# A change to a kernel

A Trainium2 kernel in raw Bass. Each change is traced through the code before it is run; then its result is given, and at the end why.

## The inputs

From the reference program:

~~~python
kernel_name = 'mk_decoder_postln_d1_seqx_r8_06e968'
~~~

The reference program's inputs, by name, type and shape:

~~~text
x: float32 [128, 64, 128]
ctx_512: float32 [128, 64, 64]
itok_BxS2xS_0_7: int32 [128, 64, 64]
L0_attn_Wq: float32 [128, 128]
L0_attn_bq: float32 [128]
L0_attn_Wk: float32 [128, 128]
L0_attn_bk: float32 [128]
L0_attn_Wv: float32 [128, 128]
L0_attn_bv: float32 [128]
L0_attn_Wo: float32 [128, 128]
L0_attn_bo: float32 [128]
L0_xattn_proj_in: float32 [8, 256, 128]
L0_xattn_proj_out: float32 [8, 128, 256]
L0_ffn_W: float32 [8, 128, 128]
L0_ffn_b: float32 [8, 128]
L0_ffn_logits: float32 [8]
L0_ffn_u: float32 [8]
~~~

## The kernel

This version passes the check below. Parts that the changes do not touch are left out, as marked.

~~~python
from contextlib import ExitStack
import concourse.bass as bass
import numpy as np
from concourse import mybir
F32 = mybir.dt.float32
F32R = mybir.dt.float32r
F16 = mybir.dt.float16
BF16 = mybir.dt.bfloat16
I32 = mybir.dt.int32
ALU = mybir.AluOpType
ACT = mybir.ActivationFunctionType
AX = mybir.AxisListType
P = 128
B, L, D = 128, 64, 128
H, HD = 16, 8
E, DH = 8, 256
K = 64
NOPS = 8
BLK = 512
NB = B * L // BLK
NT = BLK // P
NC = E * DH // P
NG, HG = 4, 4
TERM = HG * HD
ROWS = 3 * TERM
MROWS = ROWS + 2
MAXSCALE = 256.0
VC = 2 * 2 * (HD + 1)
EPS = 1e-5
SCALE = float(1.0 / np.sqrt(HD))
SLOTS = NC
ROWSLEN = D + 2 * NOPS
FIRST = 2 * D + 2 + HG
REST = 3 * D + 1 + H + E + NOPS
HB, HP = 2, 4
GROWS = 3 * 32
ROWS_SLOT = 2
PICK_SLOTS = {0: (0,), 1: (1,), 2: (2,), 4: (3,), 5: (4,), 6: (5,), 7: (6,), 8: (7,)}
TREE_SLOTS = {9: (0,), 10: (1, 2), 11: (3,), 12: (4,)}
SPLIT_SLOT = 14
GATE_SLOTS = {3: (0,), 4: (1,), 5: (2,), 7: (3,), 9: (4,), 11: (5,), 12: (6,), 13: (7,)}
KHEAD_SLOTS = {c: (c - 1,) for c in range(1, 9)}
QHEAD_SLOTS = {5: (0, 1), 7: (2, 3), 10: (4,), 11: (5,), 12: (6,), 13: (7,)}
SCORE_SLOTS = {9: (0,), 10: (1,), 11: (2,), 12: (3,), 13: (4,), 14: (5, 6), 15: (7,)}
MAX_SLOTS = {10: (0,), 11: (1,), 12: (2,), 13: (3,), 14: (4, 5), 15: (6, 7)}
LOGIT_SLOTS = {2: (0, 1), 4: (2, 3), 6: (4, 5), 8: (6, 7)}
WEIGH_SLOTS = {3: 0, 5: 1, 7: 2, 9: 3}
NORM_SLOTS = {4: 0, 6: 1, 8: 2, 10: 3}
K_SLOT, Q_SLOT, V_SLOT = 9, 11, 3
class Step:
    def __init__(self, t, i, u):
        self.t, self.i, self.u = t, i, u
        fixed = isinstance(t, int)
        self.queries = not fixed or 0 <= t + 3 < NB
        self.project = not fixed or 0 <= t + 2 < NB
        self.attend = not fixed or 0 <= t + 1 < NB
        self.experts = not fixed or 0 <= t < NB
        self.finish = not fixed or 0 <= t - 1 < NB
        self.qb, self.qu, self.qh = t + 3, 1 - u, i + 1 + u
        self.pb, self.pu, self.ph = t + 2, u, i + 1
        self.ab, self.au, self.ah = t + 1, 1 - u, i + u
        self.eb, self.eu = t, u
        self.fb, self.fu, self.fh = t - 1, 1 - u, i - 1 + u
def pipeline(eng, run, setup=None):
    for t in range(-3, 3):
        run(Step(t, t // 2, t % 2))
        if t == -3 and setup:
            setup()
    with eng.Fori(1, NB // 2 - 2) as i:
        run(Step(2 * i + 1, i, 1))
        run(Step(2 * i + 2, i + 1, 0))
    for t in range(NB - 3, NB + 1):
        run(Step(t, t // 2, t % 2))
def need(eng, sem, value):
    if isinstance(value, int) and value <= 0:
        return
    eng.wait_ge(sem, value)
def decoder_layer(nc, x_tok, x_t, gate_w, gate_e, first_c, rest_c, rows_c, w_in, w_out, ffn_w, ffn_b, out):
    ctx = ExitStack()
    with ctx:
        def sb(name, shape, dt=F32):
            return ctx.enter_context(nc.sbuf_tensor(name, shape, dt))
        def sem(name):
            return ctx.enter_context(nc.semaphore(name))
        first = sb("first", [P, FIRST])
        rest = sb("rest", [P, REST])
# ... lines 87 to 89 left out
        headmask = first[:, 2 * D + 2:2 * D + 2 + HG]
# ... lines 91 to 115 left out
        k_stack = sb("k_stack", [P, 2, NG, BLK], F16)
        k_heads = sb("k_heads", [P, NG, HG, BLK], F16)
        q_heads = sb("q_heads", [P, NG, HG, BLK], F16)
# ... lines 119 to 131 left out
        gates = sb("gates", [P, 2, E, BLK])
# ... lines 133 to 149 left out
        def bank(name, cols=512):
            return ctx.enter_context(nc.psum_tensor(name, [P, cols], F32))
# ... lines 152 to 156 left out
        ps_gate = bank("ps_gate")
        s_first, s_rest, s_rows, s_ffw = sem("s_first"), sem("s_rest"), sem("s_rows"), sem("s_ffw")
        s_raw = [sem(f"s_raw{n}") for n in range(4)]
        s_set = sem("s_set")
        s_seta = sem("s_seta")
        s_setp = sem("s_setp")
        s_sett = sem("s_sett")
        ld_xt = [sem("ld_xt0"), sem("ld_xt1")]
        ld_xtok = [sem("ld_xtok0"), sem("ld_xtok1")]
        ld_gate = [sem("ld_gate0"), sem("ld_gate1")]
        pe_q, pe_k, pe_v = sem("pe_q"), sem("pe_k"), sem("pe_v")
        qh_done, ql_done, kh_done, kl_done = sem("qh_done"), sem("ql_done"), sem("kh_done"), sem("kl_done")
        vals_done = sem("vals_done")
        kstack_in, qstack_in = sem("kstack_in"), sem("qstack_in")
        kheads_done, qheads_done = sem("kheads_done"), sem("qheads_done")
        pe_score = sem("pe_score")
        max_done = sem("max_done")
        pe_maxt = sem("pe_maxt")
        mh_done, ml_done = sem("mh_done"), sem("ml_done")
        max_in = sem("max_in")
        pe_logit = sem("pe_logit")
        exp_done = sem("exp_done")
        pe_pv = sem("pe_pv")
        rden_done = sem("rden_done")
# ... lines 181 to 199 left out
        pe_hid, hid_done, pe_moe = sem("pe_hid"), sem("hid_done"), sem("pe_moe")
        high_done = sem("high_done")
        low_even, low_odd = sem("low_even"), sem("low_odd")
        moe_done, pe_moet = sem("moe_done"), sem("pe_moet")
        pe_x2t, x2t_done, x2b_done, pe_ffn = sem("pe_x2t"), sem("x2t_done"), sem("x2b_done"), sem("pe_ffn")
        stored = sem("stored")
        WH = NC * P // 2
        ffw_all = gates[:, 0, :, 0:D]
        ffb_all = gates[:, 1, :, 0:D]
        w_raw = q_heads[:, 0:2, :, :].rearrange("p n h c -> p n (h c)").bitcast(F32)
        x2, y = ln_x[:, 1, :, :], ln_x[:, 2, :, :]
        vals_v = vals[:].rearrange("p u j m (h b x) -> p u j b h m x", h=2, b=2)
        block = ctx.enter_context(nc.Block())
        @block.sync
        def _(sp):
            sp.dma_start(first[:], first_c).then_inc(s_first, 16)
            sp.dma_start(xt[:, 0, :], x_t[0]).then_inc(ld_xt[0], 16)
            sp.dma_start(gw[:, 0, :, :], gate_w[0]).then_inc(ld_gate[0], 16)
            sp.dma_start(ge[:, 0, :, :], gate_e[0]).then_inc(ld_gate[0], 16)
            sp.dma_start(xt[:, 1, :], x_t[1]).then_inc(ld_xt[1], 16)
            sp.dma_start(rest[:], rest_c).then_inc(s_rest, 16)
            def more_setup():
                for n in range(2):
                    sp.dma_start(w_raw[:, n, :], w_in[:, WH * n:WH * (n + 1)]).then_inc(s_raw[n], 16)
                sp.dma_start(gw[:, 1, :, :], gate_w[1]).then_inc(ld_gate[1], 16)
                sp.dma_start(ge[:, 1, :, :], gate_e[1]).then_inc(ld_gate[1], 16)
                sp.dma_start(rows[:], rows_c.broadcast_to([P, ROWSLEN])).then_inc(s_rows, 16)
                for b in range(2):
                    sp.dma_start(xtok[:, b, :, :], x_tok[b]).then_inc(ld_xtok[b], 16)
                for n in range(2):
                    need(sp, s_set, n + 1)
                    sp.dma_start(w_raw[:, n, :], w_out[:, WH * n:WH * (n + 1)]).then_inc(s_raw[2 + n], 16)
                sp.dma_start(ffw_all, ffn_w).then_inc(s_ffw, 16)
                sp.dma_start(ffb_all, ffn_b.broadcast_to([P, NOPS, D])).then_inc(s_ffw, 16)
            def step(s):
                if s.attend:
                    need(sp, ml_done, s.ab + 1)
                    for n, src in enumerate((mh, ml)):
                        sp.dma_start(q_heads[ROWS + n:ROWS + n + 1, :, :, :].rearrange("o g h c -> o (g h) c"),
                                     src[:, :]).then_inc(max_in, 16)
                fixed = isinstance(s.t, int)
                if not fixed or 2 <= s.t + 3 < NB:
                    need(sp, pe_v, s.pb)
                    sp.dma_start(xt[:, s.au, :], x_t[s.t + 3]).then_inc(ld_xt[s.au], 16)
                    need(sp, picked_done, E * s.pb)
                    sp.dma_start(gw[:, s.au, :, :], gate_w[s.t + 3]).then_inc(ld_gate[s.au], 16)
                    sp.dma_start(ge[:, s.au, :, :], gate_e[s.t + 3]).then_inc(ld_gate[s.au], 16)
                if not fixed or 2 <= s.t + 2 < NB:
                    need(sp, ln_sum[0], s.ab)
                    sp.dma_start(xtok[:, s.u, :, :], x_tok[s.t + 2]).then_inc(ld_xtok[s.u], 16)
                if s.queries:
                    need(sp, kl_done, s.qb + 1)
                    for n, src in enumerate((kh, kh, kl)):
                        for g in range(NG):
                            sp.dma_start(k_stack[TERM * n:TERM * (n + 1), s.qu, g, :],
                                         src[TERM * g:TERM * (g + 1), :]).then_inc(kstack_in, 16)
                if s.queries:
                    need(sp, ql_done, s.qb + 1)
                    for n, src in enumerate((qh, ql, qh)):
                        for g in range(NG):
                            sp.dma_start(q_stack[TERM * n:TERM * (n + 1), s.qu, g, :],
                                         src[TERM * g:TERM * (g + 1), :]).then_inc(qstack_in, 16)
                if s.finish:
                    need(sp, ln_out[2], s.fb + 1)
                    sp.dma_start(out[s.fb], y).then_inc(stored, 16)
            pipeline(sp, step, more_setup)
            sp.wait_ge(stored, 16 * NB)
        @block.gpsimd
        def _(pool):
            nc.gpsimd.memset(minus_half[:], -0.5).then_inc(s_setp, 1)
            nc.gpsimd.memset(vals[:], 0.0).then_inc(s_setp, 1)
            nc.gpsimd.memset(gate_parts[:], 0.0).then_inc(s_setp, 1)
            pool.wait_ge(s_setp, 3)
            def rstd(n, b):
                need(pool, ln_eps[n], b + 1)
                nc.gpsimd.tensor_tensor(ln_rs[:, n, :], ln_ve[:, n, :], minus_half[:], ALU.pow).then_inc(ln_rstd[n], 1)
            def pick_expert(s, e):
                nc.gpsimd.tensor_scalar(picked[:, e, :, :], ge[:, s.pu, :, :], float(e), None, ALU.is_equal).then_inc(eq_done, 1)
                need(pool, eq_done, E * s.pb + e + 1)
                nc.gpsimd.tensor_tensor(picked[:, e, :, :], picked[:, e, :, :], gw[:, s.pu, :, :], ALU.mult).then_inc(picked_done, 1)
            def sum_gates(s, n):
                if n == 0:
                    need(pool, picked_done, E * (s.pb + 1))
                else:
                    need(pool, tree_done, 5 * s.pb + n)
                pk = picked[:].rearrange("p e j k -> p (e j) k")
                w = K // 2 >> n
                nc.gpsimd.tensor_tensor(pk[:, :, 0:w], pk[:, :, 0:w], pk[:, :, w:2 * w], ALU.add).then_inc(tree_done, 1)
            def split_gates(s):
# ... lines 289 to 296 left out
                need(pool, rest_done, 4 * s.pb + 2)
                nc.gpsimd.tensor_tensor(parts[1], gate[:], parts[0], ALU.subtract).then_inc(rest_done, 1)
                nc.gpsimd.tensor_tensor(gate_rest[:], gate[:], parts[0], ALU.subtract).then_inc(rest_done, 1)
                need(pool, rest_done, 4 * s.pb + 4)
                nc.gpsimd.tensor_tensor(parts[2], gate_rest[:], parts[1], ALU.subtract).then_inc(gate_done, 1)
            def low_part(s, c):
                need(pool, high_done, NC * s.eb + c + 1)
                need(pool, pe_moe, NC * s.eb + c + 1 - HB)
                nc.gpsimd.tensor_tensor(hid_l[:, c % HB, :], hid[:, c % HB, :], hid_h[:, c % HP, :].bitcast(F32),
                                        ALU.subtract).then_inc(low_odd, 1)
            def step(s):
                if s.project:
                    need(pool, gate_done, s.pb)
                    need(pool, ld_gate[s.pu], 32 * s.ph + 32)
                if s.attend:
                    if isinstance(s.t, int) and s.t == -1:
                        pool.wait_ge(s_set, 6)
                    need(pool, ld_xtok[s.au], 16 * s.ah + 16)
                    nc.gpsimd.tensor_tensor(xtok[:, s.au, :, :], xtok[:, s.au, :, :],
                                            attn_bias.unsqueeze(1).broadcast_to([P, NT, D]), ALU.add).then_inc(xb_done, 1)
                for c in range(SLOTS):
                    if s.finish and c == 3:
                        rstd(1, s.fb)
                    if s.finish and c == 4:
                        need(pool, ln_out[1], s.fb + 1)
                        need(pool, ln_sum[2], s.fb)
                        nc.gpsimd.tensor_tensor(x2b[:], x2, ffb[:].unsqueeze(1).broadcast_to([P, NT, D]),
                                                ALU.add).then_inc(x2b_done, 1)
                    if s.project:
                        for e in PICK_SLOTS.get(c, ()):
                            pick_expert(s, e)
                        for n in TREE_SLOTS.get(c, ()):
                            sum_gates(s, n)
                        if c == SPLIT_SLOT:
                            split_gates(s)
                    if s.finish and c == 10:
                        rstd(2, s.fb)
                    if s.attend and c == 13:
                        rstd(0, s.ab)
                    if s.experts and c % 2 == 1:
                        low_part(s, c)
            pipeline(pool, step)
        @block.scalar
        def _(act):
            act.wait_ge(s_first, 16)
            def setup():
                for n, dst in enumerate((win_h, win_h, wout_h, wout_h)):
                    act.wait_ge(s_raw[n], 16)
                    nc.scalar.activation(dst[:, WH * (n % 2):WH * (n % 2 + 1)], w_raw[:, n % 2, :], ACT.Copy).then_inc(s_seta, 1)
                act.wait_ge(s_set, 8)
                nc.scalar.activation(choice[:, 3, :], choice[:, 2, :], ACT.Exp, accum_out=pick[:, 1:2]).then_inc(s_seta, 1)
                act.wait_ge(s_seta, 5)
                nc.scalar.activation(pick[:, 2:3], pick[:, 1:2], ACT.Ln).then_inc(s_seta, 1)
                nc.scalar.activation(choice[:, 4, :], choice_in[:, 1, :], ACT.Ln).then_inc(s_seta, 1)
                act.wait_ge(s_seta, 7)
                nc.scalar.activation(choice[:, 5, :], choice[:, 4, :], ACT.Ln, scale=-1.0).then_inc(s_seta, 1)
            def high(psum, dst, bias, full, free, b, done):
                need(act, full, b + 1)
                need(act, free, 192 * b)
                nc.scalar.activation(dst[:], psum[:], ACT.Identity, bias=bias[:, 0:1]).then_inc(done, 1)
            def keep_gate(s, e):
                need(act, pe_gate, E * s.ab + e + 1)
                if e == 0:
                    need(act, hid_done, NC * (s.ab - 1))
                nc.scalar.activation(gates[:, s.au, e, :], ps_gate[:], ACT.Copy).then_inc(gates_done, 1)
            def keep_rows(s):
                need(act, pe_rows, s.ab + 1)
                need(act, pe_gate, E * s.ab)
                nc.scalar.activation(gate_rows[0:GROWS, :], ps_gate[0:GROWS, :], ACT.Copy).then_inc(rows_done, 1)
            def exps(s, j):
                need(act, pe_logit, 8 * s.ab + j + 1)
                if j % 2 == 0:
                    need(act, pe_pv, NT * s.ab + j // 2 - 1)
                nc.scalar.activation(probs[:, j // 2 % 2, :, j % 2, :], ps_score[j % 2][:].rearrange("p (m q) -> p m q", q=L),
                                     ACT.Exp, scale=SCALE).then_inc(exp_done, 1)
            def scale_out(n, b, dst):
                need(act, ln_shifted[n], b + 1)
                for j in range(NT):
                    last = nc.scalar.activation(dst[:, j, :], ln_x[:, n, j, :], ACT.Identity,
                                                bias=ln_shift[:, n, j:j + 1], scale=ln_rs[:, n, j:j + 1])
                last.then_inc(ln_out[n], 1)
            def k_head(s, n):
                h, g = n // 2, slice(2 * (n % 2), 2 * (n % 2) + 2)
                if n == 0:
                    need(act, kstack_in, 192 * (s.pb + 1))
                    need(act, pe_score, 8 * s.pb)
                ins = nc.scalar.activation(k_heads[0:ROWS, g, h, :], k_stack[0:ROWS, s.pu, g, :], ACT.Copy,
                                           scale=headmask[0:ROWS, h:h + 1])
                if n == 2 * HG - 1:
                    ins.then_inc(kheads_done, 1)
            def step(s):
                if s.finish:
                    need(act, pe_moe, NC * (s.fb + 1))
                    need(act, pe_ffn, s.fb)
                    nc.scalar.activation(turned[:], ps_moe[:], ACT.Copy).then_inc(moe_done, 1)
                if s.attend:
                    need(act, pe_maxt, s.ab + 1)
                    need(act, max_in, 32 * s.ab)
                    nc.scalar.activation(mh[:], ps_at[0:H, :], ACT.Copy, scale=1.0 / MAXSCALE).then_inc(mh_done, 1)
                for c in range(SLOTS):
                    if s.experts:
                        need(act, hid_done, NC * s.eb + c + 1)
                        need(act, pe_moe, NC * s.eb + c + 1 - HP)
                        nc.scalar.activation(hid_h[:, c % HP, :], hid[:, c % HB, :], ACT.Copy).then_inc(high_done, 1)
                    if s.attend and c == ROWS_SLOT:
                        keep_rows(s)
                    if s.queries and c == Q_SLOT:
                        high(ps_pf, qh, bqs, pe_q, qstack_in, s.qb, qh_done)
                    if s.queries and c == K_SLOT:
                        high(ps_pf, kh, bks, pe_k, kstack_in, s.qb, kh_done)
                    if s.finish and c == 4:
                        scale_out(1, s.fb, x2)
                    if s.finish and c == 5:
                        need(act, pe_x2t, s.fb + 1)
                        need(act, pe_moet, s.fb + 1)
                        nc.scalar.activation(turned[:], ps_pf[:], ACT.Copy).then_inc(x2t_done, 1)
                    if s.attend:
                        for j in LOGIT_SLOTS.get(c, ()):
                            exps(s, j)
                    if s.attend and c == 11:
                        need(act, pe_ot, s.ab + 1)
                        need(act, pe_op, s.ab)
                        nc.scalar.activation(o_t[:], ps_at[:], ACT.Copy).then_inc(ot_done, 1)
                    if s.finish and c == 12:
                        scale_out(2, s.fb, y)
                    if s.attend and c == 14:
                        scale_out(0, s.ab, x1[:, s.au, :, :])
                    if s.attend:
                        for e in GATE_SLOTS.get(c, ()):
                            keep_gate(s, e)
                    if s.project:
                        for n in KHEAD_SLOTS.get(c, ()):
                            k_head(s, n)
                    if s.attend and c == 15:
                        need(act, pe_x1t, s.ab + 1)
                        nc.scalar.activation(x1h[:, s.au, :], ps_at[:], ACT.Copy).then_inc(x1h_done, 1)
            pipeline(act, step, setup)
        @block.vector
        def _(dve):
            nc.vector.memset(k_stack[ROWS:MROWS, :, :, :], -MAXSCALE)
            dve.wait_ge(s_first, 16)
            dec = decay.rearrange("p (h m) -> p h m", h=2)
            count = [0]
            def did(ins):
                count[0] += 1
                ins.then_inc(s_set, 1)
                dve.wait_ge(s_set, count[0])
            def setup():
                nc.vector.memset(pick[:], 0.0)
                for n, (low_part, high_part) in enumerate(((win_l, win_h), (win_l, win_h), (wout_l, wout_h), (wout_l, wout_h))):
                    half = slice(WH * (n % 2), WH * (n % 2 + 1))
                    dve.wait_ge(s_seta, n + 1)
                    did(nc.vector.tensor_tensor(low_part[:, half], w_raw[:, n % 2, :], high_part[:, half].bitcast(F32), ALU.subtract))
                    if n == 1:
                        dve.wait_ge(s_rest, 16)
                        dve.wait_ge(s_setp, 2)
                        for par in range(2):
                            for j in range(NT):
                                for b in range(2):
                                    r = slice(L * b, L * b + L)
                                    nc.vector.tensor_copy(vals_v[r, par, j, b, :, :, HD], dec[r])
                        nc.vector.tensor_copy(ident_b[:], ident)
                        did(nc.vector.tensor_copy(select[:], expertmask.unsqueeze(2).broadcast_to([P, E, P])))
                dve.wait_ge(s_rows, 16)
                dve.wait_ge(s_sett, 1)
                did(nc.vector.tensor_tensor(attn_bias, ps_at[:, 0:D], attn_bias, ALU.add))
                did(nc.vector.tensor_reduce(pick[:, 0:1], choice_in[:, 0, :], AX.X, ALU.max))
                did(nc.vector.tensor_scalar(choice[:, 2, :], choice_in[:, 0, :], pick[:, 0:1], None, ALU.subtract))
                dve.wait_ge(s_seta, 8)
                did(nc.vector.tensor_scalar(choice[:, 6, :], choice[:, 2, :], pick[:, 2:3], None, ALU.subtract))
                did(nc.vector.tensor_tensor(choice[:, 7, :], choice[:, 6, :], choice[:, 5, :], ALU.subtract))
                did(nc.vector.tensor_reduce(pick[:, 3:4], choice[:, 7, :], AX.X, ALU.max))
                did(nc.vector.tensor_scalar(choice[:, 8, :], choice[:, 7, :], pick[:, 3:4], float(NOPS), ALU.is_lt, ALU.mult))
                did(nc.vector.tensor_tensor(choice[:, 9, :], choice[:, 8, :], iota, ALU.add))
                did(nc.vector.tensor_reduce(pick[:, 4:5], choice[:, 9, :], AX.X, ALU.min))
                did(nc.vector.tensor_scalar(choice[:, 10, :], iota, pick[:, 4:5], None, ALU.is_equal))
                dve.wait_ge(s_ffw, 32)
                for n in range(NOPS):
                    for dst, src in ((ffw, ffw_all), (ffb, ffb_all)):
                        if n == 0:
                            did(nc.vector.tensor_scalar(dst[:], src[:, 0, :], choice[:, 10, 0:1], None, ALU.mult))
                        else:
                            did(nc.vector.scalar_tensor_tensor(out=dst[:], in0=src[:, n, :], scalar=choice[:, 10, n:n + 1],
                                                               in1=dst[:], op0=ALU.mult, op1=ALU.add))
            def low(psum, dst, high, bias, ready, b, done):
                need(dve, ready, b + 1)
                nc.vector.scalar_tensor_tensor(out=dst[:], in0=psum[:], scalar=bias[:, 0:1], in1=high[:],
                                               op0=ALU.add, op1=ALU.subtract).then_inc(done, 1)
            def keep_vals(s):
                need(dve, pe_v, s.pb + 1)
                need(dve, pe_pv, NT * (s.pb - 1))
                for j in range(NT):
                    v = ps_pf[:, P * j:P * (j + 1)].rearrange("p (h m x) -> p h m x", h=2, x=HD)
                    for b in range(2):
                        r = slice(L * b, L * b + L)
                        last = nc.vector.tensor_tensor(vals_v[r, s.pu, j, b, :, :, 0:HD], v[r],
                                                       dec[r].unsqueeze(3).broadcast_to([L, 2, H // 2, HD]), ALU.mult)
                last.then_inc(vals_done, 1)
            def maximum(b, j):
                need(dve, pe_score, 8 * b + j + 1)
                if j == 0:
                    need(dve, pe_maxt, b)
                nc.vector.tensor_reduce(smax[:, j // 2, 8 * (j % 2):8 * (j % 2) + 8],
                                        ps_score[j % 2][:].rearrange("p (h k) -> p h k", k=L), AX.X,
                                        ALU.max).then_inc(max_done, 1)
            def normalise(s, j):
# ... lines 503 to 507 left out
                need(dve, rden_done, NT * s.ab + j + 1)
                for h2 in range(2):
                    for b in range(2):
                        q = 2 * h2 + b
                        r = slice(L * h2, L * h2 + L)
                        dst = o_tok[L * b:L * b + L, j, 64 * h2:64 * h2 + 64].rearrange("p (m x) -> p m x", x=HD)
                        last = nc.vector.tensor_tensor(dst, acc[r, :, q, 0:HD],
                                                       rden[r, :, q].unsqueeze(2).broadcast_to([L, H // 2, HD]), ALU.mult)
                last.then_inc(otok_done, 1)
            def q_head(s, n):
                h, pair = n % HG, n // HG
                if n == 0:
                    need(dve, qstack_in, 192 * (s.pb + 1))
                if h == 0:
                    need(dve, pe_logit, 8 * s.ab + 4 * pair + 4)
                tok = slice(2 * P * pair, 2 * P * pair + 2 * P)
                ins = nc.vector.tensor_scalar(q_heads[0:ROWS, :, h, tok], q_stack[0:ROWS, s.pu, :, tok],
                                              headmask[0:ROWS, h:h + 1], None, ALU.mult)
                if n == 2 * HG - 1:
                    ins.then_inc(qheads_done, 1)
            def stats(n, b):
                need(dve, ln_sum[n], b + 1)
                for j in range(NT):
                    last = nc.vector.bn_stats(ln_st[:, n, j, :], ln_x[:, n, j, :])
                last.then_inc(ln_stat[n], 1)
            def variance(n, b):
                for j in range(NT):
                    last = nc.vector.bn_aggr(ln_mv[:, n, j, :], ln_st[:, n, j, :])
                last.then_inc(ln_var[n], 1)
            def add_eps(n, b):
                need(dve, ln_var[n], b + 1)
                nc.vector.tensor_scalar(ln_ve[:, n, :], ln_mv[:, n, :, 1], EPS, None, ALU.add).then_inc(ln_eps[n], 1)
            def shift(n, b):
                need(dve, ln_rstd[n], b + 1)
                nc.vector.scalar_tensor_tensor(out=ln_shift[:, n, :], in0=ln_mv[:, n, :, 0], scalar=-1.0, in1=ln_rs[:, n, :],
                                               op0=ALU.mult, op1=ALU.mult).then_inc(ln_shifted[n], 1)
            def step(s):
                for c in range(SLOTS):
# ... lines 546 to 551 left out
                    if s.experts:
# ... lines 553 to 556 left out
                        nc.vector.scalar_tensor_tensor(out=hid[:, c % HB, :], in0=ps_hid[c % 2][:], scalar=0.0,
                                                       in1=gates[:, s.eu, c // 2, :], op0=ALU.max,
                                                       op1=ALU.mult).then_inc(hid_done, 1)
                    if s.finish and c == 2:
                        variance(1, s.fb)
# ... lines 562 to 568 left out
                    if s.experts and c % 2 == 1:
                        need(dve, high_done, NC * s.eb + c)
                        need(dve, pe_moe, NC * s.eb + c - HB)
                        nc.vector.tensor_tensor(hid_l[:, (c - 1) % HB, :], hid[:, (c - 1) % HB, :],
                                                hid_h[:, (c - 1) % HP, :].bitcast(F32), ALU.subtract).then_inc(low_even, 1)
                    if s.attend and c == 0:
                        need(dve, mh_done, s.ab + 1)
                        nc.vector.scalar_tensor_tensor(out=ml[:], in0=ps_at[0:H, :], scalar=1.0 / MAXSCALE, in1=mh[:],
                                                       op0=ALU.mult, op1=ALU.subtract).then_inc(ml_done, 1)
                    if s.finish and c == 0:
                        need(dve, pe_moet, s.fb + 1)
                        nc.vector.tensor_tensor(ln_x[:, 1, :, :], ps_gate[:].rearrange("p (j d) -> p j d", d=D),
                                                x1[:, s.fu, :, :], ALU.add).then_inc(ln_sum[1], 1)
                    if s.finish and c == 1:
                        stats(1, s.fb)
                    if s.project and c == V_SLOT:
                        keep_vals(s)
                    if s.finish and c == 3:
                        shift(1, s.fb)
                    if s.attend and c in NORM_SLOTS:
                        normalise(s, NORM_SLOTS[c])
                    if s.finish and c == 8:
                        need(dve, pe_ffn, s.fb + 1)
                        need(dve, stored, 16 * s.fb)
                        need(dve, x2b_done, s.fb + 1)
# ... lines 594 to 611 left out
                        nc.vector.tensor_tensor(ln_x[:, 0, :, :], ps_at[:].rearrange("p (j d) -> p j d", d=D),
                                                xtok[:, s.au, :, :], ALU.add).then_inc(ln_sum[0], 1)
                        stats(0, s.ab)
                    if s.attend and c == 14:
                        shift(0, s.ab)
                    if s.attend and c == 15:
                        need(dve, x1h_done, s.ab + 1)
                        nc.vector.tensor_tensor(x1l[:, s.au, :], ps_at[:], x1h[:, s.au, :].bitcast(F32),
                                                ALU.subtract).then_inc(x1l_done, 1)
            pipeline(dve, step, setup)
        @block.tensor
        def _(pe):
            pe.wait_ge(s_first, 16)
            def setup():
                pe.wait_ge(s_rest, 16)
                nc.tensor.matmul(ps_at[:, 0:D], bvs[:, 0:1].broadcast_to([P, P]), wo, start=True, stop=True).then_inc(s_sett, 1)
                pe.wait_ge(s_set, 6)
            def hidden(s, c):
                if c == 0:
                    need(pe, x1h_done, s.eb + 1)
                    need(pe, x1l_done, s.eb + 1)
                need(pe, hid_done, NC * s.eb + c - 1)
                w = slice(P * c, P * (c + 1))
                nc.tensor.matmul(ps_hid[c % 2][:], win_h[:, w], x1h[:, s.eu, :], start=True, stop=False)
                nc.tensor.matmul(ps_hid[c % 2][:], win_l[:, w], x1h[:, s.eu, :], start=False, stop=False)
                nc.tensor.matmul(ps_hid[c % 2][:], win_h[:, w], x1l[:, s.eu, :], start=False, stop=True).then_inc(pe_hid, 1)
            def expert_out(b, c):
                need(pe, high_done, NC * b + c + 1)
                if c == 0:
                    need(pe, moe_done, b)
                w = slice(D * c, D * (c + 1))
                nc.tensor.matmul(ps_moe[:], wout_h[:, w], hid_h[:, c % HP, :], start=(c == 0), stop=False)
                nc.tensor.matmul(ps_moe[:], wout_l[:, w], hid_h[:, c % HP, :], start=False, stop=False)
                need(pe, low_odd if c % 2 else low_even, NC // 2 * b + c // 2 + 1)
                nc.tensor.matmul(ps_moe[:], wout_h[:, w], hid_l[:, c % HB, :], start=False,
                                 stop=(c == NC - 1)).then_inc(pe_moe, 1)
            def tiles_t(dst, src, done):
                for j in range(NT):
                    last = nc.tensor.transpose(dst[:, P * j:P * (j + 1)], src(j), ident)
                last.then_inc(done, 1)
            def score(b, par, j):
                if j == 0:
                    need(pe, kheads_done, b + 1)
                    need(pe, qstack_in, 192 * (b + 1))
                if j < 2:
                    need(pe, exp_done, 8 * b - 1 + j)
                else:
                    need(pe, max_done, 8 * b + j - 1)
                for g in (2 * (j % 2), 2 * (j % 2) + 1):
                    for h in range(2):
                        tok = slice(P * (j // 2) + L * h, P * (j // 2) + L * h + L)
                        last = nc.tensor.matmul(ps_score[j % 2][L * h:L * h + L, 256 * (g % 2):256 * (g % 2) + 256],
                                                q_stack[0:ROWS, par, g, tok], k_heads[0:ROWS, g, :, tok],
                                                start=True, stop=True)
                last.then_inc(pe_score, 1)
            def logit(s, j):
                if j == 0:
# ... lines 669 to 674 left out
                for g in (2 * (j % 2), 2 * (j % 2) + 1):
                    for b in range(2):
                        tok = slice(P * (j // 2) + L * b, P * (j // 2) + L * b + L)
                        last = nc.tensor.matmul(ps_score[j % 2][L * b:L * b + L, 256 * (g % 2):256 * (g % 2) + 256],
                                                k_stack[0:MROWS, s.au, g, tok], q_heads[0:MROWS, g, :, tok],
                                                start=True, stop=True)
                last.then_inc(pe_logit, 1)
            def weigh(s, j):
                need(pe, exp_done, 8 * s.ab + 2 * j + 2)
                if j == 0:
                    need(pe, vals_done, s.ab + 1)
                    need(pe, ml_done, s.ab + 1)
                else:
                    need(pe, otok_done, NT * s.ab + j)
                for m in range(H // 2):
                    last = nc.tensor.matmul(ps_at[:, VC * m:VC * (m + 1)], probs[:, j % 2, m, :, :].rearrange("p n q -> p (n q)"),
                                            vals[:, s.au, j, m, :], start=True, stop=True)
                last.then_inc(pe_pv, 1)
            def gate_to_rows(s):
                need(pe, gate_done, s.ab + 1)
                if s.finish:
                    need(pe, ln_sum[1], s.fb + 1)
                need(pe, gates_done, E * s.ab)
                for j in range(NT):
                    last = nc.tensor.matmul(ps_gate[0:GROWS, P * j:P * (j + 1)],
                                            gate_parts[:, j, :, :].rearrange("p n e -> p (n e)"), ident_b[:], start=True, stop=True)
                last.then_inc(pe_rows, 1)
            def spread_gate(s, e):
                if e == 0:
                    need(pe, rows_done, s.ab + 1)
                need(pe, gates_done, E * s.ab + e)
                nc.tensor.matmul(ps_gate[:], select[0:GROWS, e, :], gate_rows[0:GROWS, :], start=True, stop=True).then_inc(pe_gate, 1)
            def step(s):
                if s.finish:
                    expert_out(s.fb, NC - 1)
                if s.attend:
                    need(pe, max_done, 8 * (s.ab + 1))
                    need(pe, x1l_done, s.ab)
                    for j in range(NT):
                        last = nc.tensor.transpose(ps_at[0:H, P * j:P * (j + 1)], smax[:, j, :], ident)
                    last.then_inc(pe_maxt, 1)
                if s.experts:
                    hidden(s, 0)
                for c in range(SLOTS):
# ... lines 719 to 733 left out
                    if s.project and c == V_SLOT:
                        need(pe, ql_done, s.pb + 1)
                        for j in range(NT):
                            last = nc.tensor.matmul(ps_pf[:, P * j:P * (j + 1)], xt[:, s.pu, P * j:P * (j + 1)],
                                                    wv, start=True, stop=True)
                        last.then_inc(pe_v, 1)
                    if s.finish and c == 5:
                        need(pe, ln_out[1], s.fb + 1)
# ... lines 742 to 747 left out
                    if s.finish and c == 7:
                        need(pe, x2t_done, s.fb + 1)
                        for j in range(NT):
                            last = nc.tensor.matmul(ps_pf[:, P * j:P * (j + 1)], turned[:, P * j:P * (j + 1)],
                                                    ffw[:], start=True, stop=True)
                        last.then_inc(pe_ffn, 1)
                    if s.attend:
                        for j in LOGIT_SLOTS.get(c, ()):
# ... lines 756 to 761 left out
                    if s.attend and c == 12:
                        need(pe, ot_done, s.ab + 1)
                        for j in range(NT):
                            last = nc.tensor.matmul(ps_at[:, P * j:P * (j + 1)], o_t[:, P * j:P * (j + 1)],
                                                    wo, start=True, stop=True)
                        last.then_inc(pe_op, 1)
                    if s.attend and c == ROWS_SLOT:
                        gate_to_rows(s)
                    if s.attend:
                        for e in GATE_SLOTS.get(c, ()):
                            spread_gate(s, e)
                    if s.project:
                        for j in SCORE_SLOTS.get(c, ()):
                            score(s.pb, s.pu, j)
                    if s.attend and c == 15:
                        need(pe, ln_out[0], s.ab + 1)
                        tiles_t(ps_at, lambda j: x1[:, s.au, j, :], pe_x1t)
                    if s.experts and c > 0:
                        expert_out(s.eb, c - 1)
            pipeline(pe, step, setup)
def build(nc, shapes, out_shape):
    args = [nc.dram_tensor(f"in_{name}", list(shape), dt, kind="ExternalInput").ap() for name, shape, dt in shapes]
    out = nc.dram_tensor("out_0", list(out_shape), F32, kind="ExternalOutput").ap()
    decoder_layer(nc, *args, out)
def kernel(x, ctx_512, itok_BxS2xS_0_7, L0_attn_Wq, L0_attn_bq, L0_attn_Wk, L0_attn_bk, L0_attn_Wv, L0_attn_bv,
           L0_attn_Wo, L0_attn_bo, L0_xattn_proj_in, L0_xattn_proj_out, L0_ffn_W, L0_ffn_b, L0_ffn_logits, L0_ffn_u):
    import concourse.bacc as bacc
    from concourse.bass_utils import run_bass_kernel_spmd
    def tiles(a):
        return np.ascontiguousarray(np.asarray(a).reshape(NB, NT, P, -1).transpose(0, 2, 1, 3))
    def con(a):
        return np.ascontiguousarray(a)
    x = np.asarray(x)
    slopes = np.power(np.float32(2.0), np.linspace(-4.0, -0.3, H, dtype=np.float32))
    decay = np.exp(-(np.arange(L, dtype=np.float64)[:, None] * slopes[None, :].astype(np.float64))).astype(np.float32)
    headmask = (np.arange(P)[:, None] % TERM // HD == np.arange(HG)[None, :]).astype(np.float32)
    expertmask = (np.arange(P)[:, None] % 32 == np.arange(E)[None, :]).astype(np.float32)
# ... lines 799 to 820 left out
~~~

## The check

Each version is built for the chip and then run in the instruction-level simulator with its race detector on. The run must end, and the outputs must be finite and agree with the reference within bounds. A version can fail by a data race, a semaphore race, a deadlock, NaN or inf, wrong values, a read of memory that it has not written, or a refusal by the build. The simulator fills memory that was never written with NaN and refuses most reads of bytes that still belong to an earlier tile.

## Change 1, to the kernel above

~~~diff
--- before.py
+++ after.py
@@ -46,6 +46,7 @@
 LOGIT_SLOTS = {2: (0, 1), 4: (2, 3), 6: (4, 5), 8: (6, 7)}
 WEIGH_SLOTS = {3: 0, 5: 1, 7: 2, 9: 3}
 NORM_SLOTS = {4: 0, 6: 1, 8: 2, 10: 3}
+FIRST_KHEADS = 3
 K_SLOT, Q_SLOT, V_SLOT = 9, 11, 3
 class Step:
     def __init__(self, t, i, u):
@@ -61,11 +62,13 @@
         self.ab, self.au, self.ah = t + 1, 1 - u, i + u
         self.eb, self.eu = t, u
         self.fb, self.fu, self.fh = t - 1, 1 - u, i - 1 + u
-def pipeline(eng, run, setup=None):
+def pipeline(eng, run, after_first=None, after_second=None):
     for t in range(-3, 3):
         run(Step(t, t // 2, t % 2))
-        if t == -3 and setup:
-            setup()
+        if t == -3 and after_first:
+            after_first()
+        if t == -2 and after_second:
+            after_second()
     with eng.Fori(1, NB // 2 - 2) as i:
         run(Step(2 * i + 1, i, 1))
         run(Step(2 * i + 2, i + 1, 0))
@@ -168,6 +171,7 @@
         qh_done, ql_done, kh_done, kl_done = sem("qh_done"), sem("ql_done"), sem("kh_done"), sem("kl_done")
         vals_done = sem("vals_done")
         kstack_in, qstack_in = sem("kstack_in"), sem("qstack_in")
+        first_kheads = sem("first_kheads")
         kheads_done, qheads_done = sem("kheads_done"), sem("qheads_done")
         pe_score = sem("pe_score")
         max_done = sem("max_done")
@@ -206,7 +210,7 @@
         WH = NC * P // 2
         ffw_all = gates[:, 0, :, 0:D]
         ffb_all = gates[:, 1, :, 0:D]
-        w_raw = q_heads[:, 0:2, :, :].rearrange("p n h c -> p n (h c)").bitcast(F32)
+        w_raw = gates[:, :, :, D:2 * D]
         x2, y = ln_x[:, 1, :, :], ln_x[:, 2, :, :]
         vals_v = vals[:].rearrange("p u j m (h b x) -> p u j b h m x", h=2, b=2)
         block = ctx.enter_context(nc.Block())
@@ -220,17 +224,18 @@
             sp.dma_start(rest[:], rest_c).then_inc(s_rest, 16)
             def more_setup():
                 for n in range(2):
-                    sp.dma_start(w_raw[:, n, :], w_in[:, WH * n:WH * (n + 1)]).then_inc(s_raw[n], 16)
+                    sp.dma_start(w_raw[:, n, :, :], w_in[:, WH * n:WH * (n + 1)].rearrange("p (c d) -> p c d", d=D)).then_inc(s_raw[n], 16)
                 sp.dma_start(gw[:, 1, :, :], gate_w[1]).then_inc(ld_gate[1], 16)
                 sp.dma_start(ge[:, 1, :, :], gate_e[1]).then_inc(ld_gate[1], 16)
                 sp.dma_start(rows[:], rows_c.broadcast_to([P, ROWSLEN])).then_inc(s_rows, 16)
                 for b in range(2):
                     sp.dma_start(xtok[:, b, :, :], x_tok[b]).then_inc(ld_xtok[b], 16)
+                sp.dma_start(ffw_all, ffn_w).then_inc(s_ffw, 16)
+                sp.dma_start(ffb_all, ffn_b.broadcast_to([P, NOPS, D])).then_inc(s_ffw, 16)
+            def load_w_out():
                 for n in range(2):
                     need(sp, s_set, n + 1)
-                    sp.dma_start(w_raw[:, n, :], w_out[:, WH * n:WH * (n + 1)]).then_inc(s_raw[2 + n], 16)
-                sp.dma_start(ffw_all, ffn_w).then_inc(s_ffw, 16)
-                sp.dma_start(ffb_all, ffn_b.broadcast_to([P, NOPS, D])).then_inc(s_ffw, 16)
+                    sp.dma_start(w_raw[:, n, :, :], w_out[:, WH * n:WH * (n + 1)].rearrange("p (c d) -> p c d", d=D)).then_inc(s_raw[2 + n], 16)
             def step(s):
                 if s.attend:
                     need(sp, ml_done, s.ab + 1)
@@ -262,7 +267,7 @@
                 if s.finish:
                     need(sp, ln_out[2], s.fb + 1)
                     sp.dma_start(out[s.fb], y).then_inc(stored, 16)
-            pipeline(sp, step, more_setup)
+            pipeline(sp, step, more_setup, load_w_out)
             sp.wait_ge(stored, 16 * NB)
         @block.gpsimd
         def _(pool):
@@ -342,7 +347,8 @@
             def setup():
                 for n, dst in enumerate((win_h, win_h, wout_h, wout_h)):
                     act.wait_ge(s_raw[n], 16)
-                    nc.scalar.activation(dst[:, WH * (n % 2):WH * (n % 2 + 1)], w_raw[:, n % 2, :], ACT.Copy).then_inc(s_seta, 1)
+                    nc.scalar.activation(dst[:, WH * (n % 2):WH * (n % 2 + 1)].rearrange("p (c d) -> p c d", d=D),
+                                         w_raw[:, n % 2, :, :], ACT.Copy).then_inc(s_seta, 1)
                 act.wait_ge(s_set, 8)
                 nc.scalar.activation(choice[:, 3, :], choice[:, 2, :], ACT.Exp, accum_out=pick[:, 1:2]).then_inc(s_seta, 1)
                 act.wait_ge(s_seta, 5)
@@ -382,7 +388,7 @@
                     need(act, pe_score, 8 * s.pb)
                 ins = nc.scalar.activation(k_heads[0:ROWS, g, h, :], k_stack[0:ROWS, s.pu, g, :], ACT.Copy,
                                            scale=headmask[0:ROWS, h:h + 1])
-                if n == 2 * HG - 1:
+                if n == 2 * HG - 1 or isinstance(s.t, int) and s.t == -2 and n == FIRST_KHEADS - 1:
                     ins.then_inc(kheads_done, 1)
             def step(s):
                 if s.finish:
@@ -426,11 +432,12 @@
                             keep_gate(s, e)
                     if s.project:
                         for n in KHEAD_SLOTS.get(c, ()):
-                            k_head(s, n)
+                            if not (isinstance(s.t, int) and s.t == -2 and n >= FIRST_KHEADS):
+                                k_head(s, n)
                     if s.attend and c == 15:
                         need(act, pe_x1t, s.ab + 1)
                         nc.scalar.activation(x1h[:, s.au, :], ps_at[:], ACT.Copy).then_inc(x1h_done, 1)
-            pipeline(act, step, setup)
+            pipeline(act, step, after_second=setup)
         @block.vector
         def _(dve):
             nc.vector.memset(k_stack[ROWS:MROWS, :, :, :], -MAXSCALE)
@@ -441,15 +448,17 @@
                 count[0] += 1
                 ins.then_inc(s_set, 1)
                 dve.wait_ge(s_set, count[0])
+            def need_rest():
+                dve.wait_ge(s_rest, 16)
+                dve.wait_ge(s_setp, 3)
             def setup():
                 nc.vector.memset(pick[:], 0.0)
                 for n, (low_part, high_part) in enumerate(((win_l, win_h), (win_l, win_h), (wout_l, wout_h), (wout_l, wout_h))):
                     half = slice(WH * (n % 2), WH * (n % 2 + 1))
                     dve.wait_ge(s_seta, n + 1)
-                    did(nc.vector.tensor_tensor(low_part[:, half], w_raw[:, n % 2, :], high_part[:, half].bitcast(F32), ALU.subtract))
+                    did(nc.vector.tensor_tensor(low_part[:, half].rearrange("p (c d) -> p c d", d=D), w_raw[:, n % 2, :, :],
+                                                high_part[:, half].rearrange("p (c d) -> p c d", d=D).bitcast(F32), ALU.subtract))
                     if n == 1:
-                        dve.wait_ge(s_rest, 16)
-                        dve.wait_ge(s_setp, 2)
                         for par in range(2):
                             for j in range(NT):
                                 for b in range(2):
@@ -514,6 +523,13 @@
                         last = nc.vector.tensor_tensor(dst, acc[r, :, q, 0:HD],
                                                        rden[r, :, q].unsqueeze(2).broadcast_to([L, H // 2, HD]), ALU.mult)
                 last.then_inc(otok_done, 1)
+            def first_k_heads(s):
+                need(dve, kstack_in, 192)
+                for n in range(FIRST_KHEADS, 2 * HG):
+                    h, g = n // 2, slice(2 * (n % 2), 2 * (n % 2) + 2)
+                    last = nc.vector.tensor_scalar(k_heads[0:ROWS, g, h, :], k_stack[0:ROWS, s.pu, g, :],
+                                                   headmask[0:ROWS, h:h + 1], None, ALU.mult)
+                last.then_inc(first_kheads, 1)
             def q_head(s, n):
                 h, pair = n % HG, n // HG
                 if n == 0:
@@ -581,6 +597,8 @@
                                                 x1[:, s.fu, :, :], ALU.add).then_inc(ln_sum[1], 1)
                     if s.finish and c == 1:
                         stats(1, s.fb)
+                    if isinstance(s.t, int) and s.t == -2 and c == V_SLOT:
+                        first_k_heads(s)
                     if s.project and c == V_SLOT:
                         keep_vals(s)
                     if s.finish and c == 3:
@@ -618,12 +636,13 @@
                         need(dve, x1h_done, s.ab + 1)
                         nc.vector.tensor_tensor(x1l[:, s.au, :], ps_at[:], x1h[:, s.au, :].bitcast(F32),
                                                 ALU.subtract).then_inc(x1l_done, 1)
-            pipeline(dve, step, setup)
+            pipeline(dve, step, need_rest, setup)
         @block.tensor
         def _(pe):
             pe.wait_ge(s_first, 16)
+            def need_rest():
+                pe.wait_ge(s_rest, 16)
             def setup():
-                pe.wait_ge(s_rest, 16)
                 nc.tensor.matmul(ps_at[:, 0:D], bvs[:, 0:1].broadcast_to([P, P]), wo, start=True, stop=True).then_inc(s_sett, 1)
                 pe.wait_ge(s_set, 6)
             def hidden(s, c):
@@ -652,6 +671,8 @@
             def score(b, par, j):
                 if j == 0:
                     need(pe, kheads_done, b + 1)
+                    if isinstance(b, int) and b == 0:
+                        need(pe, first_kheads, 1)
                     need(pe, qstack_in, 192 * (b + 1))
                 if j < 2:
                     need(pe, exp_done, 8 * b - 1 + j)
@@ -778,7 +799,7 @@
                         tiles_t(ps_at, lambda j: x1[:, s.au, j, :], pe_x1t)
                     if s.experts and c > 0:
                         expert_out(s.eb, c - 1)
-            pipeline(pe, step, setup)
+            pipeline(pe, step, need_rest, setup)
 def build(nc, shapes, out_shape):
     args = [nc.dram_tensor(f"in_{name}", list(shape), dt, kind="ExternalInput").ap() for name, shape, dt in shapes]
     out = nc.dram_tensor("out_0", list(out_shape), F32, kind="ExternalOutput").ap()
~~~

### Trace

1. Hunks in order.
- `FIRST_KHEADS = 3` is added. `pipeline` gets hooks after t=-3 and after t=-2.
- A semaphore `first_kheads` is added.
- `w_raw` moves from `q_heads` to `gates[:, :, :, D:2 * D]`.
- SP: the `w_in` loads are reshaped, the ffw/ffb loads move up, and the `w_out` loads go to `load_w_out` after t=-2.
- ACT: set-up copies are reshaped, set-up runs after t=-2, `k_head` at t=-2 runs only n=0..2, and the `kheads_done` increment follows n=2 there.
- DVE: `need_rest` runs after t=-3 and set-up after t=-2. `first_k_heads` does n=3..7 at c=3 of t=-2.
- PE: the rest wait stays after t=-3, the set-up matmul moves after t=-2, and `score` for b=0 also waits on `first_kheads`.

2. Shapes of the new `w_raw`. WH = 16*128/2 = 1024. One n of the view is [P, E=8, D=128], which is 1024 elements. The source `.rearrange("p (c d) -> p c d", d=D)` gives [128, 8, 128]. `ffw_all` and `ffb_all` use columns 0:128 and `w_raw` uses 128:256 of each 512-column row, so the four loads are disjoint. The view is F32 already, so dropping the bitcast is right. ACT and DVE see 3-D SBUF patterns of equal shape, and the `dst` view keeps its dtype. Legal.

3. Who overwrites `w_raw` inside set-up? `load_w_out` waits `s_set` n+1. DVE's did number n+1 reads `w_raw[:, n]` after `s_seta` n+1, which ACT posts on finishing its own read. Both readers are done before the second DMA, and ACT then waits `s_raw[2+n]`.

4. When does the pipeline first write `gates`, and is set-up finished by then? At t=-1, u=1, so au=0 and ab=0: `keep_gate` writes `gates[:, 0, e, :]` from c=3. Its `hid_done` need is 16*(-1), which drops out. DVE reads `ffw_all` late in set-up, up to s_set 13+16=29, and PE's set-up wait covers only 6. Formerly max_done of t=-2 came after DVE's set-up; now it comes before. Does another edge remain?
`ml` is written by DVE at c=0 of t=-1, after all the `did` waits, and posts `ml_done` 1. PE's `weigh(s, 0)` needs `ml_done` 1. SP sends the maxima only after `need(sp, ml_done, s.ab + 1)`. The logit waits are left out, but logit reads `q_heads[0:MROWS]`, which includes the rows SP sends.

5. Does that edge reach `keep_gate` before e=0? ACT runs `exps` j=0,1 at c=2, needing `pe_logit` 1 and 2, and `keep_gate` 0 at c=3. PE's logit loop at c=2 stands before `gate_to_rows`. The exact wait sits in left-out lines 669 to 674, which the change does not touch. In the earlier version those max rows also had to arrive before logit read them, so the chain DVE set-up, `ml_done`, SP DMA, logit, `exps`, `keep_gate` is what the data flow requires. Buffer 1 is written at t=0, later still.

6. `q_heads` no longer carries raw weights. `q_head` at t=-2 needs `pe_logit` 8*(-1)+4 = -4 for pair 0 and 0 for pair 1, so neither waits. Nothing else touches `q_heads` then. This closes.

7. Split of the first k heads. ACT: n=0 (h0, g0:2), n=1 (h0, g2:4), n=2 (h1, g0:2). DVE: n=3 (h1, g2:4), then n=4..7 (h2, h3). No overlap and no hole. `kheads_done` rises once at t=-2, since n=7 is skipped there, so the count b+1 stays right. `score` with pb=0 waits both semaphores. At t=-1 ACT's n=0 needs `pe_score` 8, which follows PE's reads of DVE's part, so the overwrite is ordered. In the Fori, t is not an int and the old path applies; `b` is not an int there either.

8. Can `kstack_in` 192 be met by the wrong increments? Block 0 sends 3*4 DMAs of 16, which is 192. Block 1's DMAs wait `kl_done` 2. Its `kh` copy at ACT c=9 of t=-2 needs `kstack_in` 192 itself, and its `kl` uses that `kh`. No second-block increment can precede the first 192. DVE's new wait therefore means all of block 0 has landed.

9. Operands of the new DVE op: FP16 [96, 2, 512] in and out, an F32 [96, 1] scalar, all from partition 0. The form matches `q_head`. `headmask` is covered by `s_first` 16. DVE is a strict FIFO by the Trainium skill's tensor-engine page, so the last op's increment stands for its five predecessors, which are independent of each other.

10. Reads of `rest` before its load. DVE's `keep_vals` at t=-2 uses `dec`, and PE's V matmul uses `wv`: both engines wait `s_rest` 16 after t=-3. `vals` was zeroed by Pool; DVE's wait rose to `s_setp` 3, ahead of `keep_vals`.

11. The decay column of `vals` is now written after `vals_done` 1. Can `weigh` read it early? Set-up's copies to `[..., HD]` precede did 3. PE waits `s_set` 6 in set-up before t=-1, and `weigh` also waits `ml_done`. `keep_vals` writes only 0:HD, so the late copies overwrite nothing. `ident_b` and `select` are first read at t=-1, also after 6.

12. Deadlock walk. SP at t=-2 needs `kl_done` 2 and `ql_done` 2, which come from t=-2 work on ACT, DVE and PE. That work needs the t=-3 stacks, `s_rest`, and the k heads, besides loads and memsets issued before t=-2. SP then waits `s_set` 1 and 2; DVE's set-up produces them from `s_seta` 1 and 2, whose `w_in` loads were issued after t=-3. The `w_out` loads follow, then `s_seta` 3 and 4. `s_sett` needs only PE finishing t=-2: the scores need `max_done`, which DVE's t=-2 gives, and `exp_done` -1 or 0. did 6 frees PE; ACT's `s_set` 8 and DVE's `s_seta` 8 alternate as before. `s_ffw` 32 was issued early. SP's `ml_done` 1 wait comes after `load_w_out`. No cycle.

13. PSUM `ps_at` in the moved set-up: t=-2 has ab=-1, so no attend access precedes it. DVE reads it in did 6 and PE waits for 6 before the smax transposes. Pool's t=-1 `s_set` 6 wait still covers `attn_bias`. `win_*` and `wout_*` are first used at t=0, behind `x1h_done` and `x1l_done`, which come after set-up on ACT and DVE.

14. Weighing. No step finds a fault. The riskiest access is `keep_gate` over `gates` while DVE could still be reading ffw; it is held by `need(sp, ml_done, s.ab + 1)` and the `pe_logit` wait of `exps`, with a small remainder in the left-out logit waits. The forecast is a pass.

Verdict before the run: it passes the check (chance of passing: 87 in 100).

### Result

The version passed the check.

## Why change 1 passed

A near version failed with a data race:

~~~text
RaceCondition: Single-core race (core 0)
READ(rest) without proper synchronization with prior op WRITE(rest) that updates s_rest to 16, but this READ only waited on s_rest >= 0. The prior op is SDMA packets on HWDGE queue of SP (qSPDynamicHW) engines 0,1,2,3,4,5,6,7,8,9,10,11,12,13,14,15 (#5 on engine 0).
Prior Instruction I-57 :  SP DMACopy out=[dt.float32@rest_set:[[417, 128], [1, 417]]] in=[dt.float32@in_rest_set:[[417, 128], [1, 417]]] queue=qSPDynamicHW mode=Copy oob_is_err=True cce_op=AluOpType.bypass single_packet=False ant_dge_precooked=True  update:S[s_rest]+=16
[cut]
~~~

From that version to this one:

~~~diff
--- before.py
+++ after.py
@@ -641,6 +641,7 @@
         def _(pe):
             pe.wait_ge(s_first, 16)
+            def need_rest():
+                pe.wait_ge(s_rest, 16)
             def setup():
-                pe.wait_ge(s_rest, 16)
                 nc.tensor.matmul(ps_at[:, 0:D], bvs[:, 0:1].broadcast_to([P, P]), wo, start=True, stop=True).then_inc(s_sett, 1)
                 pe.wait_ge(s_set, 6)
@@ -799,5 +800,5 @@
                     if s.experts and c > 0:
                         expert_out(s.eb, c - 1)
-            pipeline(pe, step, after_second=setup)
+            pipeline(pe, step, need_rest, setup)
 def build(nc, shapes, out_shape):
     args = [nc.dram_tensor(f"in_{name}", list(shape), dt, kind="ExternalInput").ap() for name, shape, dt in shapes]
~~~

The easiest place to break was the PE's first read of the constants in `rest`. In the passing kernel, PE's `setup` with `pe.wait_ge(s_rest, 16)` ran after t=-3, ahead of the V matmul at t=-2 (`if s.project and c == V_SLOT`, operand `wv`). Change 1 moves `setup` behind t=-2. A wait that moved with it would come after that matmul. The version keeps it early: `need_rest` holds the wait and `pipeline(pe, step, need_rest, setup)` runs it after t=-3.

The near version left the wait inside `setup` and called `pipeline(pe, step, after_second=setup)`. Its message names a READ of `rest` that "only waited on s_rest >= 0" against the SP load I-57 that adds 16. The two versions differ only in those PE lines, so the unordered reader is on PE. Likely it is the V matmul; the reader is cut from the message, and the definition of `wv` is left out.

The deciding rule comes from the message and agrees with the Trainium skill's DMA page: only the full 16 on the semaphore means the data has landed. DVE has its own `need_rest` for `keep_vals`.

The trace in hindsight. The forecast was right. Step 10 decided it: `wv` and `dec` are read at t=-2, and both engines wait `s_rest` 16 after t=-3.

Step 4 is false in "up to s_set 13+16=29": 15 `did` calls precede the loop's 16, so the last is 31. Step 9 is false in "its five predecessors": n=3..7 is five operations, so four precede the last. Neither changes the verdict.

Steps 4 and 5 rest on left-out logit waits for `keep_gate` against DVE's late reads of `ffw_all`; step 10 rests on left-out definitions. The simulator pass settles both doubts for the checker; a chip run is not run.

To carry over. When set-up is moved later in a pipeline, list each wait inside it and find the first read or write that it guards in the steps it now follows; unless another wait, or an explicit drain or barrier, ahead of that access already covers what it guards against, directly or through another engine, the wait must stay ahead of it on the same engine.
